# A change to a kernel

A Trainium2 kernel in raw Bass. Each change is traced through the code before it is run; then its result is given, and at the end why.

## The inputs

From the reference program:

~~~python
kernel_name = 'mk_early_fusion_d1_tok_img768_r4_755968'
~~~

The reference program's inputs, by name, type and shape:

~~~text
x: float32 [32, 64, 64, 3]
txt: float32 [32, 32, 192]
L0_tok_W: float32 [768, 192]
L0_tok_b: float32 [192]
L0_tok_pos_emb: float32 [16, 192]
L0_attn_Wq: float32 [192, 192]
L0_attn_bq: float32 [192]
L0_attn_Wk: float32 [192, 192]
L0_attn_bk: float32 [192]
L0_attn_Wv: float32 [192, 192]
L0_attn_bv: float32 [192]
L0_attn_Wo: float32 [192, 192]
L0_attn_bo: float32 [192]
L0_ffn_gate_w: float32 [8, 192]
L0_ffn_w13: float32 [8, 1024, 192]
L0_ffn_w2: float32 [8, 192, 512]
L0_ffn_norm_w: float32 [8, 192]
~~~

## The kernel

This version passes the check below. Parts that the changes do not touch are left out, as marked.

~~~python
from contextlib import ExitStack
import numpy as np
import concourse.bass as bass
from concourse import mybir
F32 = mybir.dt.float32
F32R = mybir.dt.float32r
BF16 = mybir.dt.bfloat16
U32 = mybir.dt.uint32
ALU = mybir.AluOpType
ACT = mybir.ActivationFunctionType
AX = mybir.AxisListType
P = 128
# ... lines 13 to 17 left out
S = NPATCH + NTXT
D = 192
# ... lines 20 to 22 left out
HALF = 64
WIDE = HALF + S
GROUPS = 4
GT = 3
GP = 4
NT = GROUPS * GT
NPAIR = GROUPS * GP
# ... lines 30 to 33 left out
CC, CR = 4, CAP // 4
# ... lines 35 to 65 left out
    for lo in (0, HALF):
# ... lines 67 to 93 left out
def build(nc, patches, hinit, posb, tokb, tokw, wqkg, wv, wo, wot, gate, w13, w2, normw,
          rope, mask, small, order, number, ident, out):
    slots = nc.dram_tensor("slots", (E * CAP, ROW), F32, kind="Internal").ap()
    with ExitStack() as ctx:
        def sb(name, shape, dt=F32):
            return ctx.enter_context(nc.sbuf_tensor(name, shape, dt))
        def sem(name):
            return ctx.enter_context(nc.semaphore(name))
        idle_sb = sb("idle_sb", [P, 512], BF16)
        ident_sb = sb("ident_sb", [P, P])
# ... lines 104 to 148 left out
        wide = blank[:, at:at + 2 * D].rearrange("p (n d) -> p n d", n=2)
# ... lines 150 to 175 left out
        pT = sb("pT", [P, 2, HEADS // 2, WIDE])
# ... lines 177 to 216 left out
        tok = sb("tok", [CR, E, CC], U32)
        sc = [ctx.enter_context(nc.psum_tensor(f"scores{i}", [P, 2, 512], F32)) for i in range(2)]
        b4 = ctx.enter_context(nc.psum_tensor("bank4", [P, 512], F32))
        b5 = ctx.enter_context(nc.psum_tensor("bank5", [P, 512], F32))
        b6 = ctx.enter_context(nc.psum_tensor("bank6", [P, 512], F32))
        b7 = ctx.enter_context(nc.psum_tensor("bank7", [P, 512], F32))
        up_bank = [sc[0][:, 0, :], sc[0][:, 1, :], sc[1][:, 0, :], sc[1][:, 1, :]]
        s_idle = sem("idle_operand_ready")
        s_patch = sem("patches_in"); s_patch_rest = [sem(f"patches{g}_in") for g in range(1, GROUPS)]
        s_tokw = sem("tokw_in"); s_posb = sem("posb_in"); s_tokb = sem("tokb_in"); s_posum = sem("pos_bias_sum")
        s_h0 = sem("first_text_in"); s_h = sem("other_text_in")
        s_ident = sem("ident_in"); s_small = sem("small_in")
        s_wqkg = [sem("wqkg0_in"), sem("wqkg1_in")]
        s_rope = [sem(f"rope_phase{i}_in") for i in range(GT)]
        s_mask = sem("mask_in"); s_order = sem("order_in")
        s_wv = [sem("wv0_in"), sem("wv1_in")]
        s_wo = [sem("wo0_in"), sem("wo1_in")]
        s_wot = [sem("wot0_in"), sem("wot1_in")]
        s_gatew = [sem("gate0_in"), sem("gate1_in")]
        s_ptok_in = sem("patch_tokens_placed"); s_ptok_pool = sem("last_patch_tokens_placed")
        s_kzero = sem("keys_zeroed"); s_zeroed = sem("rows_zeroed"); s_zero = sem("zero_ready")
        s_ids = sem("ids_ready")
        s_h_out = sem("h_out")
        s_pe_tok = sem("patch_product"); s_ptok = sem("patch_tokens_ready")
        s_place = sem("place_ready"); s_placed = sem("first_patches_placed"); s_hin = sem("first_h_ready")
        s_pre = sem("vector_pre_step"); s_ready = sem("buffers_ready"); s_maskb = sem("mask_bf16"); s_before = sem("order_bf16")
        s_gmean = sem("gate_mean"); s_gatec = sem("gate_centred"); s_wog = sem("output_gate_product")
        s_wogc = sem("output_gate_copied")
        s_stat = sem("statistics1"); s_var1 = sem("variance1_ready"); s_rstd1 = sem("rstd1_ready")
        s_xn = sem("xn_ready"); s_xt = sem("xn_turned"); s_xT = sem("xT_ready")
        s_qkp = sem("qk_product"); s_std = sem("std1_ready"); s_rot = sem("rope_parts")
        s_k = sem("k_ready"); s_q = sem("q_ready")
        s_kt = sem("k_turned"); s_qt = sem("q_turned"); s_kbd = sem("keys_ready"); s_qT = sem("qT_ready")
# ... lines 250 to 256 stand in the diff
        s_top = sem("logits_sorted"); s_choice = sem("choice_ready")
        sR = sem("vector_step_R"); s_hots = sem("hots_ready"); s_pos = sem("positions"); s_posr = sem("positions_read")
        s_gap = sem("logit_gap"); s_ratio = sem("ratio_ready"); s_slot = sem("slot_ready")
        s_disp = sem("slots_written")
        s_raw = [sem("w13_in_even"), sem("w13_in_odd")]; s_w2 = [sem("w2_in_even"), sem("w2_in_odd")]
        s_nw = [sem(f"norm_w{i}_in") for i in range(3)]
        s_zs = [sem(f"rows_of_expert{e}_in") for e in range(E)]
        s_zn = sem("z_scaled"); s_zt = sem("z_turned"); s_zh = sem("z_high"); s_z = sem("z_ready")
        s_wh = sem("weights_high"); s_wl = sem("weights_rest")
        s_up = sem("up_product"); s_silu = sem("silu_ready"); s_hT = sem("hidden_ready")
        s_down = sem("down_product"); s_xw = sem("x_weighted"); s_yw = sem("y_weighted")
        s_tok = sem("token_index"); s_number = sem("numbers_in"); s_first = sem("first_rows_in")
        s_zxh = sem("late_z_high"); s_zxl = sem("late_z_rest"); s_hot0 = sem("chose_first_expert"); s_place1 = sem("late_place"); s_add = sem("added")
        block = ctx.enter_context(nc.Block())
        def parts(e, m):
            return (slice(0, CAP // 2), slice(CAP // 2, CAP)) if (e, m) == (E - 1, MH - 1) else (slice(0, CAP),)
        def place_patches(queue, batches, done):
            hg = h_all[:, :, :].rearrange("p (g t) d -> p g t d", t=GT)
            for b in batches:
                at = b * S
                queue.dma_start(hg[at % P:at % P + NPATCH, 1:GROUPS, at // P, :],
                                ptok_sb[b * NPATCH:(b + 1) * NPATCH, 1:GROUPS, :]).then_inc(done, 16)
        @block.sync
        def _(sp):
            sp.dma_start(patch_sb[:, :, 0:P], patches[:, :, 0:P]).then_inc(s_patch, 16)
            ro = rope.rearrange("p (i a d) -> p i a d", i=GT, a=2)
            def load_patches(g):
                sp.dma_start(patch_sb[:, :, g * P:(g + 1) * P], patches[:, :, g * P:(g + 1) * P]).then_inc(s_patch_rest[g - 1], 16)
            def load_rope(i):
                sp.dma_start(rope_sb[:, i, :, :], ro[:, i, :, :]).then_inc(s_rope[i], 16)
            sp.dma_start(wqkg0_sb[:, :], wqkg[0:P, :]).then_inc(s_wqkg[0], 16)
            sp.dma_start(wqkg1_sb[:, :], wqkg[P:D + 1, :]).then_inc(s_wqkg[1], 16)
            load_patches(1)
# ... lines 290 to 303 left out
            for n, lo in enumerate((0, D1)):
# ... lines 305 to 323 left out
            def residual(lo, hi):
                sp.wait_ge(s_row, 2 * hi)
                sp.dma_start(ho[:, lo:hi, :], h_all[:, lo:hi, :]).then_inc(s_h_out, 16)
# ... lines 327 to 348 left out
        def _(pe):
# ... lines 350 to 352 left out
            def patch_product(g, bank):
                if g >= 1:
                    pe.wait_ge(s_patch_rest[g - 1], 16)
                for k in range(PK):
                    mm = pe.matmul(bank[:, 0:D], patch_sb[:, k, g * P:(g + 1) * P], tokw_sb[:, k, :],
                                   start=(k == 0), stop=(k == PK - 1))
                mm.then_inc(s_pe_tok, 1)
            def turn_x(t, bank):
                pe.wait_ge(s_xn, t + 1)
                pe.transpose(bank[:, 0:P], xn[:, 0:D0], ident_sb[:, :])
                pe.transpose(bank[0:D1, P:2 * P], xn[:, D0:D], ident_sb[:, :]).then_inc(s_xt, 1)
# ... lines 364 to 370 left out
            def turn_qk(t):
# ... lines 372 to 374 left out
                for n in range(2):
                    mm = pe.transpose(b7[:, n * P:(n + 1) * P], kk[:, n * P:(n + 1) * P], ident_sb[:, :])
                mm.then_inc(s_kt, 1)
                pe.wait_ge(s_q, t + 1)
                for n in range(3):
                    mm = pe.transpose(b4[:, n * P:(n + 1) * P], qp[:, n * P:(n + 1) * P], ident_sb[:, :])
                mm.then_inc(s_qt, 1)
            def v_product(j):
                pe.wait_ge(s_xT, last_tile(j) + 1)
                if j >= 1:
                    pe.wait_ge(s_v, 4 * j)
                g, lo = (j // GP) % 2, (j % GP) * 2 * S
                for x, w, first in ((xT0, wv0_sb, True), (xT1, wv1_sb, False)):
                    for two in range(2):
                        mm = pe.matmul(b5[two * HALF:two * HALF + S, 0:D], x[:, g, lo + two * S:lo + (two + 1) * S],
                                       w[:, :], start=first, stop=not first)
                mm.then_inc(s_vp, 1)
            def scores(j):
                pe.wait_ge(s_qT, last_tile(j) + 1)
                pe.wait_ge(s_kbd, 4 * (last_tile(j) + 1))
                if j >= 2:
                    pe.wait_ge(s_pT, 2 * (j - 1))
                    pe.wait_ge(s_rdT, j - 1)
                bank = sc[j % 2]
                g, at = (j // GP) % 2, (j % GP) * 2 * S
                causal = maskb_sb[:, :].unsqueeze(1)
                for r in range(2):
                    for lo in (0, HALF):
                        at64 = r * HALF
                        pe.matmul(bank[lo:lo + HALF, r, 0:6 * S], identb_sb[at64:at64 + HALF, at64:at64 + HALF],
                                  causal[at64:at64 + HALF].to_broadcast([HALF, 6, S]), start=True, stop=False)
                for n in range(3):
                    for two in range(2):
                        for r in range(2):
                            lo, at64, cols = two * HALF, r * HALF, slice(at + two * S, at + (two + 1) * S)
# ... lines 410 to 434 stand in the diff
                if j == 0:
                    pe.wait_ge(s_ptok, GROUPS)
                elif j < NPAIR - 1:
                    pe.wait_ge(s_oT, j)
                    t = projected(j)
                    if t is not None:
                        pe.wait_ge(s_lg, t + 1)
                for two in range(2):
                    lo = two * HALF
                    for p in range(HEADS // 2):
                        at, col = 32 * (p % 4), p // 4 * P + lo
                        mm = pe.matmul(b6[at:at + 32, col:col + S],
# ... lines 447 to 452 stand in the diff
                pe.matmul(b6[:, 0:D + E], oT0[:, g, lo:lo + P], wo0_sb[:, :], start=True, stop=False)
                pe.matmul(b6[:, 0:D + E], oT1[:, g, lo:lo + P], wo1_sb[:, :], start=False, stop=True).then_inc(s_proj, 1)
            def positions(b, bank):
                pe.wait_ge(s_hots, b + 1)
                if b == 0:
                    pe.wait_ge(s_before, 1)
                n = len(BATCHES[b])
                for i in range(n):
                    for q in range(i):
                        pe.matmul(bank[:, i * E:(i + 1) * E], every_sb[:, :], hots[:, q, :], start=(q == 0), stop=False)
                    pe.matmul(bank[:, i * E:(i + 1) * E], before_sb[:, :], hots[:, i, :], start=(i == 0), stop=True)
                for q in range(n):
                    mm = pe.matmul(bank[:, n * E:(n + 1) * E], every_sb[:, :], hots[:, q, :], start=(q == 0), stop=(q == n - 1))
                mm.then_inc(s_pos, 1)
            def open_first():
                for bank in (b4, b5):
                    pe.matmul(bank[:, 0:CAP], idle_sb[:, 0:P], idle_sb[:, 0:CAP], start=True, stop=False)
            def turn_first():
                pe.wait_ge(s_zn, 1)
                for c in range(CC):
                    cols = slice(c * CR, (c + 1) * CR)
                    pe.matmul(b4[:, cols], first_rows[:, c, 0:D0], zn[:, c, 0:CR], start=False, stop=False)
                    for lo in (0, D1):
                        pe.matmul(b5[lo:lo + D1, cols], first_rows[:, c, D0:D], zn[:, c, 0:CR], start=False, stop=False)
            def place_late(q, n, z, last=False):
                return pe.matmul((b4, b5)[n][:, 0:CAP], z[:, q, n * P:(n + 1) * P], place1[q],
                                 start=False, stop=last)
            def centre_gate():
                for n in range(2):
                    pe.wait_ge(s_gatew[n], 16)
                pe.matmul(sc[0][:, 1, 0:E], mean_sb[:, :], gate_sb[:, 0, :], start=True, stop=False)
                pe.matmul(sc[0][:, 1, 0:E], mean_sb[0:D1, :], gate_sb[0:D1, 1, :], start=False, stop=True).then_inc(s_gmean, 1)
            def gate_behind_output():
                for n in range(2):
                    pe.wait_ge(s_wot[n], 16)
                for n, (w, cols) in enumerate(((P, slice(0, P)), (D1 + 1, slice(P, D + 1)))):
                    o = sc[1][0:w, 1, n * E:(n + 1) * E]
                    pe.matmul(o, wot0_sb[:, cols], gatec_sb[:, 0, :], start=True, stop=False)
                    mm = pe.matmul(o, wot1_sb[:, cols], gatec_sb[0:D1, 1, :], start=False, stop=True)
                mm.then_inc(s_wog, 1)
# ... lines 493 to 496 left out
            patch_product(0, b7)
            pe.wait_ge(s_ptok, 1)
            pe.wait_ge(s_place, 1)
            for t in range(GT):
                pe.matmul(sc[t // 2][:, t % 2, 0:D], place_sb[:, t * P:(t + 1) * P], ptok_sb[:, 0, :],
                          start=True, stop=True).then_inc(s_placed, 1)
            patch_product(1, sc[1][:, 1, :])
            turn_x(0, b7)
            pe.wait_ge(s_wqkg[0], 16)
            pe.wait_ge(s_wqkg[1], 16)
            stay_warm(2, b6)
            pe.wait_ge(s_ready, 1)
            qk_product(0)
            turn_x(1, b5)
            centre_gate()
            pe.wait_ge(s_hin, GT)
            qk_product(1, sc[1][:, 0, :])
            turn_qk(0)
            patch_product(2, b6)
            pe.wait_ge(s_maskb, 1)
            for j in range(NPAIR - 1):
                i = j % GP
                xt, qk, qkt = front(j)
                back = j >= 1
                if j == 0:
                    pe.wait_ge(s_gatec, 2)
                if j == 1:
                    pe.wait_ge(s_rot, 2)
                    pe.wait_ge(s_wogc, 2)
                scores(j)
                if back:
                    turn_probs(j - 1)
                if i == 2:
                    v_product(j)
                if xt is not None:
                    if i != 2 and back:
                        pe.wait_ge(s_v, 4 * j)
                    turn_x(xt, b7 if i == 2 else b5)
                if qkt is not None:
                    turn_qk(qkt)
                if j == 0:
                    pe.wait_ge(s_ptok, 2)
                    gate_behind_output()
                if j == NPAIR - 2:
# ... lines 541 to 546 stand in the diff
                    if i == 2 and j >= GP:
                        pe.wait_ge(s_posr, j // GP)
                    qk_product(qk)
                if i == 1:
                    v_product(j)
                    if j >= GP:
                        pe.wait_ge(s_qT, GT * (j // GP + 1))
                        positions(j // GP - 1, b4)
                if j == NPAIR - 3:
                    stay_warm(3, sc[(j - 1) % 2][:, 0, :])
                if j == NPAIR - 2:
                    stay_warm(2, b7)
                if i in (0, 3):
                    if j == 0:
                        for n in range(2):
                            pe.wait_ge(s_wv[n], 16)
                    v_product(j)
                if j == 0:
                    pe.wait_ge(s_ptok, 3)
                    patch_product(3, b6)
                t = projected(j)
                if j == NPAIR - 2:
                    stay_warm(3, b7)
                if t is not None:
                    project(t)
# ... lines 572 to 584 stand in the diff
            open_first()
            project(NT - 2)
            pe.wait_ge(s_place1, 1)
            pe.wait_ge(s_zxl, 1)
            for n in range(2):
                place_late(0, n, zh)
                place_late(0, n, zl)
            project(NT - 1, b7)
            pe.wait_ge(s_place1, 2)
            pe.wait_ge(s_zxl, 2)
            for n in range(2):
                place_late(1, n, zh)
                place_late(1, n, zl)
            stay_warm(3, sc[1][:, 0, :])
            positions(4, sc[0][:, 0, :])
            turn_first()
            pe.wait_ge(s_place1, 3)
            pe.wait_ge(s_zxl, 3)
            for n in range(2):
                place_late(2, n, zh)
                place_late(2, n, zl)
            pe.wait_ge(s_place1, 4)
            pe.wait_ge(s_zxh, 4)
            for n in range(2):
                place_late(3, n, zh)
            pe.wait_ge(s_zxl, 4)
            for n in range(2):
                place_late(3, n, zl, last=True).then_inc(s_zt, 1)
            stay_warm(4, sc[1][:, 1, :])
            def turn(e):
                pe.wait_ge(s_zn, e + 1)
                if e >= 1:
                    pe.wait_ge(s_z, 2 * e)
                for n, bank in enumerate((b4, b5)):
                    for c in range(CC):
                        mm = pe.transpose(bank[:, c * CR:(c + 1) * CR], zn[:, c, n * P:(n + 1) * P],
                                          ident_sb[0:CR, 0:CR])
                    mm.then_inc(s_zt, 1)
            def expert(e):
# ... lines 624 to 626 left out
                for m in range(MH):
# ... lines 628 to 630 left out
                    for r in range(2):
# ... lines 632 to 641 left out
                        mm = pe.matmul(o, wbl[:, par, cols], z1[:, par, :], start=False, stop=True)
                    mm.then_inc(s_up, 1)
# ... lines 644 to 646 left out
                def down(c, parts, o):
                    for m in parts:
                        mm = pe.matmul(o, hT[:, m, c * CR:(c + 1) * CR], w2_sb[:, par, m, :],
                                       start=(m == 0), stop=(m == MH - 1))
                    return mm
                if e + 1 < E:
                    for c, parts in ((0, (0, 1, 2)), (2, (0, 1, 2)), (0, (3,)), (2, (3,)),
# ... lines 654 to 662 left out
                        mm = down(c, parts, (b6, b7)[c // 2][0:CR, (c % 2) * D:(c % 2 + 1) * D])
                        if c % 2 == 1:
                            mm.then_inc(s_down, 1)
                else:
                    banks = (b6, b7, b4, b5)
                    pe.wait_ge(s_yw, CC * e)
                    pe.wait_ge(s_z, 2 * E)
                    for c in range(CC):
                        pe.wait_ge(s_hT, MH * e + (3 if c < 2 else MH + 1))
                        for m in range(MH):
                            if c < 2 and m == MH - 1:
                                pe.wait_ge(s_hT, MH * (e + 1))
                            mm = pe.matmul(banks[c][0:CR, 0:D], hT[:, m, c * CR:(c + 1) * CR], w2_sb[:, par, m, :],
                                           start=(m == 0), stop=(m == MH - 1))
                        mm.then_inc(s_down, 1)
# ... lines 678 to 681 left out
        def _(act):
            act.dma_start(tokw_sb, tokw).then_inc(s_tokw, 16)
            act.dma_start(ident_sb[:, :], ident).then_inc(s_ident, 16)
# ... lines 685 to 697 left out
            def copy_q(t):
                g, lo = (t // GT) % 2, (t % GT) * P
                act.wait_ge(s_qt, t + 1)
                act.copy(qT[:, g, :, lo:lo + P], b4[:, 0:3 * P].rearrange("p (n k) -> p n k", n=3)).then_inc(s_qT, 1)
            def copy_k(t):
                g, lo = (t // GT) % 2, (t % GT) * P
                act.wait_ge(s_kt, t + 1)
                for n in range(4):
                    act.copy(kbd[32 * n:32 * n + 32, g, :, n % 2, lo:lo + P],
                             b7[32 * n:32 * n + 32, 0:2 * P].rearrange("p (b k) -> p b k", b=2)).then_inc(s_kbd, 1)
            def copy_v(j):
                act.wait_ge(s_vp, j + 1)
                if j >= 2:
                    act.wait_ge(s_pv, j - 1)
                for two in range(2):
                    for odd in range(2):
                        row, lo = two * HALF, odd * HALF
                        act.copy(vbd[lo:lo + S, j % 2, two, :, odd, 0:HD],
                                 b5[row:row + S, 0:D].rearrange("p (a b d) -> p a b d", b=2, d=HD)[:, :, odd, :]).then_inc(s_v, 1)
            def exponent(j):
                act.wait_ge(s_sh, j + 1)
                if j >= 2:
                    act.wait_ge(s_pt, 2 * (j - 1))
                    act.wait_ge(s_half, j - 1)
                act.activation(pr[:, j % 2, :, 0:S], sm[:, :].rearrange("p (h k) -> p h k", k=S), ACT.Exp,
                               scale=HD ** -0.5).then_inc(s_exp, 1)
            def copy_probs(j):
                if j >= 2:
                    act.wait_ge(s_pv, j - 1)
                for r in range(2):
                    act.wait_ge(s_pt, 2 * j + r + 1)
                    act.copy(pT[:, j % 2, 3 * r:3 * r + 3, :].rearrange("p a b -> p (a b)"),
                             sc[j % 2][:, r, 0:3 * WIDE]).then_inc(s_pT, 1)
# ... lines 731 to 742 stand in the diff
                    ins = act.copy(rdT[0:n, j % 2, 2 * r:2 * r + 2, :],
                                   sc[j % 2][0:n, r, 3 * WIDE:3 * WIDE + P].rearrange("p (a b) -> p a b", a=2)[:, :, 0:S])
                ins.then_inc(s_rdT, 1)
            def weight(b):
                n = len(BATCHES[b])
                act.wait_ge(s_gap, b + 1)
                act.activation(ratio[:, 0:n], gapd[:, 0:n], ACT.Exp).then_inc(s_ratio, 1)
            def late_high(q):
                t = LATE[q]
                act.wait_ge(s_row, 2 * (t + 1))
                rms = rows[:, t, RMS_COL:RMS_COL + 1]
                act.mul(zh[:, q, 0:D0], rows[:, t, 0:D0], rms)
                act.mul(zh[:, q, D0:2 * P].rearrange("p (a d) -> p a d", a=2),
                        rows[:, t, D0:D].unsqueeze(1).to_broadcast([P, 2, D1]), rms).then_inc(s_zxh, 1)
            def split_high(e, n):
                par = e % 2
                if n == 0:
                    act.wait_ge(s_raw[par], 48 * (e // 2 + 1))
                if e >= 2 and n == 0:
                    act.wait_ge(s_up, MH * (e - 1))
                act.copy((wah, wbh)[n][:, par, :], (rawa_sb, rawb_sb)[n]).then_inc(s_wh, 1)
            act.wait_ge(s_ident, 16)
            act.copy(identb_sb[:, :], ident_sb[:, :])
            act.wait_ge(s_mask, 16)
            act.copy(maskb_sb[:, :], mask_sb[:, :]).then_inc(s_maskb, 1)
            copy_x(0, b7)
            copy_x(1, b5)
            act.wait_ge(s_kzero, 1)
            copy_k(0)
            copy_q(0)
            for j in range(NPAIR - 1):
                i = j % GP
                xt, qk, qkt = front(j)
# ... lines 776 to 782 stand in the diff
                    copy_q(qkt)
                if j == 0:
                    copy_k(qkt)
                    for n, w in enumerate((P, D1 + 1)):
# ... lines 787 to 792 stand in the diff
                if i == 1 and j >= GP:
# ... lines 794 to 818 stand in the diff
            act.wait_ge(s_first, 16)
            for c in range(CC):
                ins = act.mul(zn[:, c, 0:CR], ident_sb[0:CR, 0:CR], first_rows[:, c, RMS_COL:RMS_COL + 1])
            ins.then_inc(s_zn, 1)
            late_high(2)
            late_high(3)
            def prepare(e):
                par = e % 2
                act.wait_ge(s_zt, 2 * e + 1)
                if e >= 2:
                    act.wait_ge(s_up, MH * (e - 1))
                act.mul(z0h[:, par, :], b4[:, 0:CAP], nw0_sb[:, e:e + 1]).then_inc(s_zh, 1)
                act.wait_ge(s_zt, 2 * e + 2)
                act.mul(z1[:, par, :], b5[:, 0:CAP], nw1_sb[:, e:e + 1]).then_inc(s_zh, 1)
            def weigh_x(e):
                act.wait_ge(s_zs[e], 16)
                if e >= 1:
                    act.wait_ge(s_yw, CC * e)
                for c in range(CC):
                    ins = act.mul(xw[:, c, :], zs[:, e, c, 0:D], zs[:, e, c, W_COL + e:W_COL + e + 1])
                ins.then_inc(s_xw, 1)
            for n in range(3):
                act.wait_ge(s_nw[n], 16)
            weight(4)
            prepare(0)
            for e in range(E):
                for m in range(MH):
                    act.wait_ge(s_up, MH * e + m + 1)
                    if e >= 1 or m >= 2:
                        act.wait_ge(s_hT, MH * e + m - 1)
                    for cols in parts(e, m):
                        act.activation(sg[:, m % 2, cols], up_bank[2 * (m % 2)][:, cols], ACT.Silu).then_inc(s_silu, 1)
                    if e + 1 < E and m < 2:
# ... lines 852 to 859 left out
        def _(dve):
# ... lines 861 to 872 left out
            dve.tensor_copy(place_sb[:, :].rearrange("p (b s) -> p b s", s=S)[:, :, 0:NPATCH],
                            ident_sb[:, :].rearrange("p (b s) -> p b s", s=NPATCH)).then_inc(s_place, 1)
            stat = [0]
            def statistics(tiles, n):
                lo, hi = tiles[0], tiles[-1] + 1
# ... lines 878 to 887 left out
                dve.tensor_scalar(ve1[:, lo:hi], mv[:, lo:hi, 1], LN_EPS, None, ALU.add).then_inc(s_var1, 1)
            def deviation(tiles, n):
                lo, hi = tiles[0], tiles[-1] + 1
                dve.wait_ge(s_rstd1, n + 1)
                dve.tensor_tensor(std1[:, lo:hi], ve1[:, lo:hi], rstd1[:, lo:hi], ALU.mult).then_inc(s_std, 1)
# ... lines 893 to 918 left out
            def shift(j):
# ... lines 920 to 922 left out
                four = sc[j % 2][:, :, 0:6 * S].rearrange("p g (h k) -> p g h k", k=S)
# ... lines 924 to 928 left out
            def invert(j):
                dve.wait_ge(s_sum, j + 1)
                if j >= 2:
                    dve.wait_ge(s_wide, j - 1)
                dve.tensor_reduce(den[0:WIDE, :], quarters[0:WIDE], AX.X, ALU.add).then_inc(s_den, 1)
                dve.wait_ge(s_den, 2 * j + 1)
                dve.reciprocal(rden[0:WIDE, j % 2, :], den[0:WIDE, :]).then_inc(s_den, 1)
            def divide(j, b6=b6):
                dve.wait_ge(s_rdT, j + 1)
                dve.wait_ge(s_pv, j + 1)
# ... lines 939 to 995 left out
            def assign_slots(b, bank):
                tiles = BATCHES[b]
                n, lo, hi = len(tiles), tiles[0], tiles[-1] + 1
# ... lines 999 to 1005 left out
                dve.tensor_tensor(slot[:, 2 * lo:2 * hi], over[:, 0:2 * n], base[:, 0:2 * n], ALU.add)
            def finish_slots(b):
                tiles = BATCHES[b]
                n, lo, hi = len(tiles), tiles[0], tiles[-1] + 1
# ... lines 1010 to 1015 left out
                dve.tensor_tensor(rows[:, lo:hi, W_COL:W_COL + E], wk[:, 0:n, 0, :], wk[:, 0:n, 1, :],
# ... lines 1017 to 1023 left out
            def pick(b):
                tiles = BATCHES[b]
                n, lo, hi = len(tiles), tiles[0], tiles[-1] + 1
                if b >= 1:
                    dve.wait_ge(s_slot, b)
                dve.wait_ge(s_choice, hi)
                link(dve.tensor_copy(chosen[:, 0:n, :], choice[:, lo:hi, 0:2]))
# ... lines 1031 to 1037 left out
                dve.tensor_tensor(gapd[:, 0:n], top[:, lo:hi, 1], top[:, lo:hi, 0], ALU.subtract).then_inc(s_diff, 1)
            def scale_gap(b):
                tiles = BATCHES[b]
                n, lo, hi = len(tiles), tiles[0], tiles[-1] + 1
                dve.wait_ge(s_diff, b + 1)
                dve.wait_ge(s_pw, hi)
                dve.tensor_tensor(gapd[:, 0:n], gapd[:, 0:n], pw[:, lo:hi, 0], ALU.mult).then_inc(s_gap, 1)
# ... lines 1045 to 1047 left out
            def assign(b, bank):
                tiles = BATCHES[b]
                n, lo, hi = len(tiles), tiles[0], tiles[-1] + 1
                dve.wait_ge(s_pos, b + 1)
                dve.tensor_tensor(pos[:, 0:n, :], bank[:, 0:n * E].rearrange("p (a e) -> p a e", e=E),
                                  count[:, :].unsqueeze(1).to_broadcast([P, n, E]), ALU.add).then_inc(s_asg, 1)
                if b < 2:
                    split_rest(0, b)
                else:
                    dve.wait_ge(s_number, 16)
                    dve.wait_ge(s_hot0, 1)
                    dve.wait_ge(s_asg, 8 * b + 1)
                    late_place(0, n - 1)
                dve.wait_ge(s_ratio, b + 1)
                dve.tensor_scalar(total[:, 0:n], ratio[:, 0:n], 1.0, None, ALU.add).then_inc(s_asg, 1)
                at = 8 * b
                dve.wait_ge(s_asg, at + 1)
                dve.tensor_tensor(posk[:, 0:n, :, :], hot[:, 0:n, :, :],
                                  pos[:, 0:n, :].unsqueeze(2).to_broadcast([P, n, 2, E]), ALU.mult).then_inc(s_asg, 1)
                dve.wait_ge(s_asg, at + 2)
                dve.reciprocal(wts[:, 0:n, 0], total[:, 0:n]).then_inc(s_asg, 1)
                dve.wait_ge(s_asg, at + 3)
                dve.tensor_reduce(pk[:, 0:2 * n], posk[:, 0:n, :, :].rearrange("p a b e -> p (a b) e"), AX.X,
                                  ALU.add).then_inc(s_asg, 1)
                dve.wait_ge(s_asg, at + 4)
                dve.tensor_tensor(wts[:, 0:n, 1], wts[:, 0:n, 0], ratio[:, 0:n], ALU.mult).then_inc(s_asg, 1)
                dve.wait_ge(s_asg, at + 5)
                dve.scalar_tensor_tensor(base[:, 0:2 * n], chosen[:, 0:n, :].rearrange("p a b -> p (a b)"), float(CAP),
                                         pk[:, 0:2 * n], ALU.mult, ALU.add)
                dve.tensor_scalar(over[:, 0:2 * n], pk[:, 0:2 * n], float(CAP), FAR, ALU.is_ge, ALU.mult).then_inc(s_asg, 1)
                dve.wait_ge(s_asg, at + 6)
                dve.tensor_tensor(wk[:, 0:n, :, :], hot[:, 0:n, :, :],
                                  wts[:, 0:n, :].unsqueeze(3).to_broadcast([P, n, 2, E]), ALU.mult).then_inc(s_asg, 1)
                dve.wait_ge(s_asg, at + 7)
                dve.tensor_tensor(slot[:, 2 * lo:2 * hi], over[:, 0:2 * n], base[:, 0:2 * n], ALU.add)
                dve.wait_ge(s_asg, at + 8)
                dve.tensor_tensor(rows[:, lo:hi, W_COL:W_COL + E], wk[:, 0:n, 0, :], wk[:, 0:n, 1, :],
                                  ALU.add).then_inc(s_slot, 1)
# ... lines 1086 to 1091 stand in the diff
                invert(z)
                divide(a)
                take_positions(3, b4)
                assign_slots(3, b4)
                divide(z, b7)
                finish_slots(3)
                residual(NT - 2)
                dve.wait_ge(s_hot0, 2)
                late_place(1, 0)
                late_rest(1)
                residual(NT - 1, b7)
                pick(4)
                norm2(NT - 2)
                take_positions(4, sc[0][:, 0, :])
                dve.wait_ge(s_hot0, 3)
                late_place(2, 0)
                norm2(NT - 1)
                late_place(3, 1)
                scale_gap(4)
                late_rest(2)
                late_rest(3)
                assign_slots(4, sc[0][:, 0, :])
                finish_slots(4)
            dve.wait_ge(s_posb, 16)
            dve.wait_ge(s_tokb, 16)
            dve.tensor_tensor(posb_sb[:, :], posb_sb[:, :], tokb_sb[:, :], ALU.add).then_inc(s_posum, 1)
            dve.wait_ge(s_posum, 1)
            def patch_tokens(g, bank):
                dve.wait_ge(s_pe_tok, g + 1)
                dve.tensor_tensor(ptok_sb[:, g, :], bank[:, 0:D], posb_sb[:, :], ALU.add).then_inc(s_ptok, 1)
            patch_tokens(0, b7)
            dve.wait_ge(s_h0, 16)
            for t in range(GT):
                dve.wait_ge(s_placed, t + 1)
                dve.tensor_tensor(h_all[:, t, :], sc[t // 2][:, t % 2, 0:D], h_all[:, t, :], ALU.add).then_inc(s_hin, 1)
                dve.wait_ge(s_hin, t + 1)
                statistics((t,), t)
                if t == 1:
                    dve.wait_ge(s_rstd1, 1)
                    norm1(0)
            for t in range(2):
                deviation((t,), t)
            norm1(1)
            deviation((2,), 2)
            patch_tokens(1, sc[1][:, 1, :])
            rotate(0)
            dve.wait_ge(s_gmean, 1)
            for n in range(2):
                w = (P, D1)[n]
                dve.tensor_tensor(gatec_sb[0:w, n, :], gate_sb[0:w, n, :], sc[0][0:w, 1, 0:E], ALU.subtract).then_inc(s_gatec, 1)
            norm1(2)
            rotate(1, sc[1][:, 0, :])
# ... lines 1144 to 1149 stand in the diff
                t = projected(j - 1)
                if t is not None:
                    norm2(t)
                if i == 1 and j >= GP:
                    route(g - 1)
                if 2 <= j <= GROUPS:
                    deviation(range(GT * (j - 1), GT * j), GT + j - 2)
                if j >= 1:
                    divide(j - 1)
                if j == NPAIR - 2:
                    shift(j + 1)
                if 1 <= j < GROUPS:
                    if j == 1:
                        dve.wait_ge(s_ptok_in, 16 * 5)
                        dve.wait_ge(s_ptok_pool, 16 * 3)
                    statistics(range(GT * j, GT * (j + 1)), GT + j - 1)
                nxt = front(j + 1)[0]
                if nxt is not None:
                    if nxt % GT == 0:
                        dve.wait_ge(s_rstd1, GT + nxt // GT)
                    norm1(nxt)
                if i == 1 and j >= GP:
                    assign(g - 1, b4)
                if qk is not None:
# ... lines 1174 to 1180 stand in the diff
                if t is not None:
                    residual(t)
            last_pairs()
            def scale(e):
                dve.wait_ge(s_zs[e], 16)
                if e >= 1:
                    dve.wait_ge(s_zt, 2 * e)
                dve.tensor_copy(tok[:, e, :], zs[:, e, :, ID_COL]).then_inc(s_tok, 1)
                rms = zs[:, e, :, RMS_COL:RMS_COL + 1]
                dve.tensor_tensor(zn[:, :, 0:D], zs[:, e, :, 0:D], rms.to_broadcast([CR, CC, D]), ALU.mult)
                dve.tensor_tensor(zn[:, :, D:2 * P], zs[:, e, :, D0:D], rms.to_broadcast([CR, CC, D1]),
                                  ALU.mult).then_inc(s_zn, 1)
            def z_rest(e):
                par = e % 2
                dve.wait_ge(s_zh, 2 * e + 1)
                dve.scalar_tensor_tensor(z0l[:, par, :], b4[:, 0:CAP], nw0_sb[:, e:e + 1],
                                         z0h[:, par, :].bitcast(F32), ALU.mult, ALU.subtract).then_inc(s_z, 1)
                dve.wait_ge(s_zh, 2 * e + 2)
                low = z1[D1:P, par, :]
                dve.scalar_tensor_tensor(low, b5[D1:P, 0:CAP], nw1_sb[D1:P, e:e + 1],
                                         low.bitcast(F32), ALU.mult, ALU.subtract).then_inc(s_z, 1)
            def weigh(e, c, o):
                dve.scalar_tensor_tensor(yw[:, c, :], o, zs[:, e, c, W_COL + e:W_COL + e + 1], xw[:, c, :],
                                         ALU.mult, ALU.add).then_inc(s_yw, 1)
            z_rest(0)
            for e in range(E):
                more = e + 1 < E
                for m in range(MH):
                    if e >= 1 and m == 0:
                        dve.wait_ge(s_down, 2 * e)
                    for n, cols in enumerate(parts(e, m)):
                        dve.wait_ge(s_silu, MH * e + m + n + 1)
                        dve.tensor_tensor(hT[:, m, cols], sg[:, m % 2, cols], up_bank[2 * (m % 2) + 1][:, cols],
                                          ALU.mult).then_inc(s_hT, 1)
# ... lines 1215 to 1226 left out
                for c in range(CC):
                    if more:
                        if c % 2 == 0:
                            dve.wait_ge(s_down, 2 * e + c // 2 + 1)
                        weigh(e, c, (b6, b7)[c // 2][0:CR, (c % 2) * D:(c % 2 + 1) * D])
                    else:
                        dve.wait_ge(s_down, 2 * e + c + 1)
                        weigh(e, c, (b6, b7, b4, b5)[c][0:CR, 0:D])
        @block.gpsimd
        def _(pool):
            pool.memset(keys[:, 0:4 * 2 * GTOK], 0.0).then_inc(s_kzero, 1)
            def rstd(tiles, n):
                lo, hi = tiles[0], tiles[-1] + 1
                pool.wait_ge(s_var1, n + 1)
                pool.tensor_tensor(rstd1[:, lo:hi], ve1[:, lo:hi], small_sb[:, POW0:POW0 + hi - lo],
# ... lines 1242 to 1258 left out
            def add_up(j):
                pool.wait_ge(s_exp, j + 1)
                if j >= 1:
                    pool.wait_ge(s_sum, j)
                pool.tensor_tensor(halves[0:WIDE], pr[0:WIDE, j % 2, :, 0:S // 2], pr[0:WIDE, j % 2, :, S // 2:S],
                                   ALU.add).then_inc(s_half, 1)
                pool.wait_ge(s_half, j + 1)
                if j >= 1:
                    pool.wait_ge(s_den, 2 * j)
                pool.tensor_tensor(quarters[0:WIDE], halves[0:WIDE, :, 0:S // 4], halves[0:WIDE, :, S // 4:S // 2],
                                   ALU.add).then_inc(s_sum, 1)
# ... lines 1270 to 1292 left out
            for j in range(NPAIR - 1):
# ... lines 1294 to 1298 left out
                if j == NPAIR - 2:
                    add_up(NPAIR - 1)
# ... lines 1301 to 1374 left out
~~~

## The check

Each version is built for the chip and then run in the instruction-level simulator with its race detector on. The run must end, and the outputs must be finite and agree with the reference within bounds. A version can fail by a data race, a semaphore race, a deadlock, NaN or inf, wrong values, a read of memory that it has not written, or a refusal by the build. The simulator fills memory that was never written with NaN and refuses most reads of bytes that still belong to an earlier tile.

## Change 1, to the kernel above

~~~diff
--- before.py
+++ after.py
@@ -250,7 +250,7 @@
         s_vp = sem("v_product"); s_v = sem("v_ready")
         s_sc = sem("scores"); s_mx = sem("maximum_ready"); s_sh = sem("scores_shifted"); s_exp = sem("exp_ready")
         s_pt = sem("probs_turned"); s_pT = sem("pT_ready")
-        s_pv = sem("values_product"); s_half = sem("halves_added"); s_sum = sem("quarters_added"); s_den = sem("denominators"); s_wide = sem("denominators_spread")
+        s_pv = sem("values_product"); s_half = sem("halves_added"); s_sum = sem("quarters_added"); s_den = sem("denominators"); s_wide = sem("denominators_spread"); s_rt = sem("denominators_turned")
         s_rdT = sem("denominators_copied"); s_oT = sem("oT_ready"); s_proj = sem("projection")
         s_res = sem("residual_added"); s_lg = sem("logits_ready"); sC = sem("vector_step_C"); s_st2 = sem("statistics2"); s_diff = sem("logit_difference"); s_asg = sem("assign_step")
         s_vp2 = sem("variance2_ready"); s_pw = sem("rstd2_rms_ready"); s_row = sem("row_ready")
@@ -410,25 +410,14 @@
                             mm = pe.matmul(bank[lo:lo + S, r, 2 * n * S:2 * (n + 1) * S], qT[at64:at64 + HALF, g, n, cols],
                                            kbd[at64:at64 + HALF, g, n // 2, :, cols], start=False, stop=(n == 2))
                 mm.then_inc(s_sc, 1)
-            def turn_probs(j, last=False):
+            def turn_probs(j):
                 pe.wait_ge(s_exp, j + 1)
                 for p in range(HEADS // 2):
                     mm = pe.transpose(sc[j % 2][:, p // 3, (p % 3) * WIDE:(p % 3 + 1) * WIDE],
                                       pr[0:WIDE, j % 2, 2 * p:2 * p + 2, :].rearrange("p a b -> p (a b)"),
                                       ident_sb[0:WIDE, 0:WIDE])
-                    if last and p % 3 == 2:
+                    if p % 3 == 2:
                         mm.then_inc(s_pt, 1)
-                if not last:
-                    spread_weights(j)
-            def spread_weights(j):
-                pe.wait_ge(s_wide, j + 1)
-                for r, (lo, hi) in enumerate(((0, P), (P, D))):
-                    mm = pe.matmul(sc[j % 2][0:hi - lo, r, 3 * WIDE:4 * WIDE], wide[0:WIDE, j % 2, lo:hi],
-                                   ident_sb[0:WIDE, 0:WIDE], start=True, stop=True)
-                    if j < NPAIR - 1:
-                        mm.then_inc(s_pt, 1)
-                if j == NPAIR - 1:
-                    mm.then_inc(s_pt, 1)
             def values(j, b6=b6):
                 pe.wait_ge(s_pT, 2 * (j + 1))
                 pe.wait_ge(s_v, 4 * (j + 1))
@@ -447,6 +436,12 @@
                                        vbd[:, j % 2, two, p, :, :].rearrange("p a b -> p (a b)"),
                                        pT[:, j % 2, p, lo:lo + S], start=True, stop=True)
                 mm.then_inc(s_pv, 1)
+            def spread_weights(j):
+                pe.wait_ge(s_wide, j + 1)
+                for r, (lo, hi) in enumerate(((0, P), (P, D))):
+                    mm = pe.matmul(sc[j % 2][0:hi - lo, r, 3 * WIDE:4 * WIDE], wide[0:WIDE, j % 2, lo:hi],
+                                   ident_sb[0:WIDE, 0:WIDE], start=True, stop=True)
+                mm.then_inc(s_rt, 1)
             def project(t, b6=b6):
                 pe.wait_ge(s_oT, pairs_for(t))
                 g, lo = (t // GT) % 2, (t % GT) * P
@@ -541,6 +536,7 @@
                     stay_warm(4, b7)
                 if back:
                     values(j - 1)
+                    spread_weights(j - 1)
                 if j == NPAIR - 2:
                     scores(NPAIR - 1)
                 if qk is not None:
@@ -572,13 +568,14 @@
             a, z = NPAIR - 2, NPAIR - 1
             turn_probs(a)
             v_product(z)
-            turn_probs(z, last=True)
+            turn_probs(z)
             stay_warm(2, b7)
             values(a)
+            spread_weights(a)
             positions(3, b4)
-            pe.wait_ge(s_pT, 2 * NPAIR)
+            values(z, b7)
             spread_weights(z)
-            values(z, b7)
+            pe.wait_ge(s_rdT, a + 1)
             stay_warm(2, sc[0][:, 0, :])
             pe.wait_ge(s_posr, 4)
             pe.wait_ge(s_v, 4 * NPAIR)
@@ -731,12 +728,11 @@
             def widen(j):
                 act.wait_ge(s_den, 2 * j + 2)
                 if j >= 2:
-                    act.wait_ge(s_pt, 2 * (j - 1))
+                    act.wait_ge(s_rt, j - 1)
                 act.copy(wide[0:WIDE, j % 2, :].rearrange("p (h d) -> p h d", h=HEADS),
                          rden[0:WIDE, j % 2, :].unsqueeze(2).to_broadcast([WIDE, HEADS, HD])).then_inc(s_wide, 1)
             def copy_weights(j):
-                if j == NPAIR - 1:
-                    act.wait_ge(s_pt, 2 * NPAIR + 1)
+                act.wait_ge(s_rt, j + 1)
                 if j >= 2:
                     act.wait_ge(s_oT, j - 1)
                 for r, n in ((0, P), (1, D1)):
@@ -776,7 +772,6 @@
                 back = j >= 1
                 if back:
                     copy_probs(j - 1)
-                    copy_weights(j - 1)
                 if xt is not None:
                     copy_x(xt, b7 if i == 2 else b5)
                 if qkt is not None:
@@ -787,6 +782,8 @@
                         act.wait_ge(s_wo[n], 16)
                         act.wait_ge(s_wog, 1)
                         act.copy((wo0_sb, wo1_sb)[n][:, D:D + E], sc[1][0:w, 1, n * E:(n + 1) * E]).then_inc(s_wogc, 1)
+                if back:
+                    widen(j - 1)
                 exponent(j)
                 if qkt is not None and j >= 1:
                     copy_k(qkt)
@@ -794,25 +791,25 @@
                     weight(j // GP - 1)
                 if i in (1, 2):
                     copy_v(j)
+                if back:
+                    copy_weights(j - 1)
                 if i in (0, 3):
                     copy_v(j)
                 if j == 0:
                     act.wait_ge(s_order, 16)
                     act.copy(before_sb[:, :], orderf_sb[:, :]).then_inc(s_before, 1)
-                if j < NPAIR - 2:
-                    widen(j)
                 if j in (GP - 1, 2 * GP - 1):
                     split_high(0, j // GP)
                 if j == NPAIR - 3:
                     late_high(0)
             a, z = NPAIR - 2, NPAIR - 1
             exponent(z)
+            copy_probs(a)
             widen(a)
-            copy_probs(a)
-            copy_weights(a)
             copy_v(z)
             copy_probs(z)
             widen(z)
+            copy_weights(a)
             copy_weights(z)
             weight(3)
             late_high(1)
@@ -1086,6 +1083,7 @@
                 dve.tensor_tensor(count[:, :], bank[:, n * E:(n + 1) * E], count[:, :], ALU.add).then_inc(s_posr, 1)
             def last_pairs():
                 a, z = NPAIR - 2, NPAIR - 1
+                invert(a)
                 pick(3)
                 scale_gap(3)
                 norm2(NT - 3)
@@ -1144,6 +1142,8 @@
             for j in range(NPAIR - 1):
                 i, g = j % GP, j // GP
                 xt, qk, qkt = front(j)
+                if j >= 1:
+                    invert(j - 1)
                 shift(j)
                 if j == 0:
                     patch_tokens(2, b6)
@@ -1174,7 +1174,6 @@
                     rotate(qk)
                 if j == 0:
                     patch_tokens(3, b6)
-                invert(j)
                 if j == NPAIR - 2:
                     late_rest(0)
                 t = projected(j)
~~~

### Trace

1. The hunks in order.
- Semaphore `s_rt` is added.
- `turn_probs` loses `last` and always increments `s_pt` at p = 2 and 5. The spread is no longer inside it.
- `spread_weights` moves after `values` and increments `s_rt` once per pair. It writes `sc[j % 2]`, columns 3*WIDE to 4*WIDE, both banks.
- In the PE loop, `spread_weights(j - 1)` follows `values(j - 1)`.
- In the PE tail the order becomes turn(a), v(z), turn(z), values(a), spread(a), positions, values(z, b7), spread(z). Then `pe.wait_ge(s_rdT, a + 1)` stands before `stay_warm(2, sc[0][:, 0, :])`.
- `widen` waits `s_rt >= j - 1`, and `copy_weights` waits `s_rt >= j + 1`.
- In the ACT loop, `copy_weights(j - 1)` leaves the head and lands after `copy_v` of i in (1, 2). `widen(j - 1)` comes before `exponent(j)`.
- The ACT tail is exp(z), probs(a), widen(a), v(z), probs(z), widen(z), weights(a), weights(z).
- On DVE, `invert(j - 1)` opens iteration j, and `invert(a)` opens `last_pairs`.

2. Do the counts of `s_pt` still fit? Each `turn_probs(j)` gives 2, so after pair j the value is 2j + 2. `copy_probs` waits 2j + 1 and 2j + 2, one per bank. `exponent(j)` waits 2(j - 1), which means turn(j - 2) is complete; for j = 2 that is 2. All fit, and the pair-15 special case is gone along with its odd count.

3. `s_rt` is incremented only by PE, once per pair, on the second matmul. `widen(2)` waits 1, so spread(0) has read `wide[:, 0]`. `widen(15)` waits 14, so spread(13) has read slot 1. `copy_weights(15)` waits 16. PE matmuls complete in program order, so the increment covers both banks.

4. `rden` and `den`. `invert(j)` waits `s_wide >= j - 1`, hence widen(j - 2) has read slot j % 2. The single `den` is rewritten only after `s_sum >= j + 1`, and `add_up(j)` waits `s_den >= 2 * j` before its second add. The previous reciprocal has therefore finished. Pair 15: add_up(15) needs 30, which `invert(a)` gives at the head of `last_pairs`, ahead of `invert(z)`. There is no cycle.

5. Does the moved spread collide with `copy_probs` in the same banks? `values(j)` begins with `pe.wait_ge(s_pT, 2 * (j + 1))`, so both halves have been read before spread(j) writes. Its start flag clears bits in the bank, but the transposed probabilities are complete and already copied. The tail uses the same order for a and z.

6. Deadlock, trip j = 1 (i = 1).
- PE: scores(1), turn(0), values(0), spread(0), v_product(1).
- ACT: probs(0), widen(0), exp(1), copy_v(1), weights(0).
- DVE: invert(0), shift(1), and later divide(0), which waits `s_rdT >= 1`.
- copy_v(1) needs v_product(1), which stands behind spread(0), and spread(0) needs widen(0), already issued.

Trip j = 14 (i = 2): v_product(14) comes early, then values(13), spread(13), scores(15). scores(15) waits `s_rdT >= 14`, which is weights(13). That needs spread(13) and copy_v(14), both fed earlier.

Tail: weights(14) waits for widen(15), which needs invert(15). DVE issues that before `divide(a)`. PE waits `s_rdT >= 15` only after both spreads. Nothing cycles in the printed lines.

7. Who else writes `sc` between a spread and the read by `copy_weights`? `scores(j)` waits `s_rdT >= j - 1`, so weights(j - 2) is done. The tail's `stay_warm` on `sc[0]` has the new wait for 15. The later one on `sc[1][:, 0, :]` follows `project(NT - 1, b7)`, whose `s_oT` wait follows divide(15) and so weights(15). One writer in the loop remains: `if j == NPAIR - 3: stay_warm(3, sc[(j - 1) % 2][:, 0, :])`. At j = 13 this is `sc[0]`, bank 0, the bank of pair 12.

8. PE at j = 13 (i = 1), leaving aside the calls that depend on `front`: scores(13), turn(12), values(12), spread(12), v_product(13), positions(2, b4), then `stay_warm(3, sc[0][:, 0, :])`. ACT at j = 13, leaving aside the same calls: probs(12), widen(12), exp(13), weight(2), copy_v(13), then weights(12). The last reads `sc[0][0:n, 0, 3 * WIDE:3 * WIDE + P]`. Is there an edge from weights(12) to `stay_warm`?
- values(12) waits `s_pT >= 26`, `s_v >= 52`, `s_oT >= 12` and possibly `s_lg`. `s_oT` 12 stands for divide(11), hence weights(11) only.
- spread(12) waits `s_wide >= 13`, which is before weights(12).
- v_product(13) waits `s_v >= 52`, from copy_v(12), and an earlier `s_xT`.
- `pe.wait_ge(s_qT, GT * (j // GP + 1))` is `s_qT >= 12`, from copy_q(11). ACT issues its `copy_q` before `exponent`, ahead of weights(12).
- positions(2) waits `s_hots >= 3`. DVE calls `route(g - 1)` before `divide(j - 1)`, the only printed DVE step that waits for `s_rdT` 13.

None of these carries weights(12).

9. The reverse direction makes it worse. weights(12) stands behind copy_v(13), which needs `s_vp >= 14` from v_product(13). PE then has only positions(2) before `stay_warm`, while ACT has four copies. Before the change, weights(12) stood directly behind probs(12), ahead of any `copy_q` of that trip; the head position also put it before `exponent(13)`. The move took away whatever order those later ACT increments gave.

10. Is it really a conflict? The body of `stay_warm` is left out, but its argument is a PE output bank, the whole of `sc[0][:, 0, :]`. The PSUM page of the Trainium skill says a TensorE write and a ScalarE access in one bank and quadrant at once raise a collision even at disjoint columns, with no arbitration. If its columns reach 3*WIDE, the spread denominators are overwritten as well. Bodies of `route` and the Pool loop are left out; an edge through them would have to wait for `s_rdT` 13 or `s_oT` 13, and no printed line does so.

11. Remaining places. `scores(14)` waits `s_rdT >= 13`, so it is safe, but it comes after the loop's `stay_warm`. `rdT[j % 2]` is guarded by `s_oT >= j - 1`. The `stay_warm` calls on b7 are untouched by the move.

12. Weighing: the counts and queue orders hold, and no deadlock shows. The one open place is PE's `stay_warm` on `sc[0]` bank 0 at j = 13 against ACT's `copy_weights(12)`. The change guards the same pattern in the tail with `s_rdT` but leaves the loop bare. The forecast is a data race or PSUM bank conflict there; wrong values from overwritten denominators rank behind it.

Verdict before the run: it fails with a data race (chance of passing: 14 in 100).

### Result

The version failed with a data race.

~~~text
PsumBankConflict: PSUM bank conflict (core 0): Activation READ(scores0) and the earlier PE WRITE(scores0) both use PSUM bank 0, partitions 0-31, and nothing orders them: the earlier instruction is PE instruction #741 and engine Activation is only synchronized with PE instructions through #729.
Prior Instruction I-1155 :  PE Matmult out=[dt.float32@scores0_set:[[1024, 128], [1, 512]]] in=[dt.bfloat16@idle_sb_set:[[512, 128], [1, 512]], dt.bfloat16@idle_sb_set:[[512, 128], [1, 128]]] start_tensor_calc=True stop_tensor_calc=True tile_size=(128, 128) tile_position=(0, 0) 
Current Instruction I-2423 : ACT TensorCopy wait:S[oT_ready]>=11 out=[dt.float32@blank_set+3846:[[6060, 128], [1, 96]]] in=[dt.float32@scores0_set+336:[[1024, 128], [64, 2], [1, 48]]] 
~~~

## Trying a fix

Steps 7 to 9 found it: in trip 13 the PE writes `scores0` bank 0 through #741 from `stay_warm`, while ACT's `copy_weights(12)` (`oT_ready` 11, column 336) knows the PE only through #729. The PE must wait for `s_rdT` 13 first, as the tail's new wait does.

~~~diff
--- before.py
+++ after.py
@@ -550,4 +550,5 @@
                         positions(j // GP - 1, b4)
                 if j == NPAIR - 3:
+                    pe.wait_ge(s_rdT, j)
                     stay_warm(3, sc[(j - 1) % 2][:, 0, :])
                 if j == NPAIR - 2:
~~~

`copy_weights(12)` raises `s_rdT` to 13, so at j = 13 the wait covers its read of both banks. It needs `spread_weights(12)` and `copy_v(13)`, whose `v_product(13)` is already issued; positions(2) also stands ahead of the wait, so no cycle shows in the printed lines. The tail has its own wait. The remaining risk is a later fault hidden by this one, perhaps in the left-out Pool order around `add_up(NPAIR - 1)`; a pass is more likely. Chance of passing: 82 in 100.

The patched version passed the check.

The run confirms that no conflict or deadlock is left in the check's run; the patched version was not run on a chip. The wait cures the fault: the PE cannot write the bank before ACT has read it, and the change's order of copies stays. It gives up the overlap of `stay_warm` with `copy_weights(12)`. The printed code shows no second place to mend. The forecast's Pool risk rested on left-out lines and did not show.

## Why change 1 failed

The rule that decides is that two engines may not use one PSUM bank and quadrant without an order between them. It is in the message and on the PSUM page of the Trainium skill.

Before the change, `copy_weights(12)` stood ahead of the `copy_q` of that trip, and the PE waits for `s_qT` 12 before `stay_warm`. If `copy_q(11)` falls in trip 13, that wait ordered the pair. This is likely only, as `front` is left out.

Nothing in the change keeps a chip from making the two accesses at once, or from writing the bank before ACT reads it; neither version was run on a chip.

The trace in hindsight. The forecast was right. Steps 7 to 9 decided it, and their semaphore counts recount correctly, as does the `s_den` 30 of step 4. Step 10 rested on left-out bodies: `stay_warm`, `route` and the Pool loop. The message settles that the write spans 512 columns and that nothing orders the two accesses. Step 10 looked only for `s_rdT` 13 or `s_oT` 13; an ACT increment issued after weights(12) would also have served. Step 9 does not name what protected the old order, though step 8 had the likely edge in hand, the `s_qT >= 12` wait. Overwritten denominators, ranked second, have the same cause, and the patched version's wait removes them.

To carry over. When a PSUM read is moved later in its engine's queue, list every later access by another engine to the same bank and quadrant, warm-up matmuls included, and find for each a wait, direct or through a third engine, on an increment made by that read or by a later compute instruction or explicit drain in its queue.
